# A change to a kernel

A Trainium2 kernel in raw Bass. Each change is traced through the code before it is run; then its result is given, and at the end why.

## The inputs

From the reference program:

~~~python
kernel_name = 'mk_adaln_d2_jaxref_r8_f45a03'
~~~

The reference program's inputs, by name, type and shape:

~~~text
L0_attn_data: float32 [1, 2048, 512]
L0_attn_mask: int32 [512, 512]
L0_attn_weight: float32 [512, 512]
L0_attn_bias: float32 [512]
L0_ffn_gate_w: float32 [1376, 512]
L0_ffn_up_w: float32 [1376, 512]
L0_ffn_down_w: float32 [512, 1376]
L0_ffn_gate_a: float32 [16, 512]
L0_ffn_gate_b: float32 [1376, 16]
L0_ffn_up_a: float32 [16, 512]
L0_ffn_up_b: float32 [1376, 16]
L0_ffn_down_a: float32 [16, 1376]
L0_ffn_down_b: float32 [512, 16]
L0_c: float32 [1, 512]
L0_wmod: float32 [512, 3072]
L1_attn_W_in: float32 [2048, 512]
L1_attn_conv_w: float32 [1024, 4]
L1_attn_conv_b: float32 [1024]
L1_attn_W_x: float32 [64, 1024]
L1_attn_W_dt: float32 [1024, 32]
L1_attn_b_dt: float32 [1024]
L1_attn_A_log: float32 [1024, 16]
L1_attn_D: float32 [1024]
L1_attn_W_out: float32 [512, 1024]
L1_ffn_base_W: float32 [512, 512]
L1_ffn_router_W: float32 [8, 512]
L1_ffn_lora_A: float32 [8, 512, 16]
L1_ffn_lora_B: float32 [8, 16, 512]
L1_c: float32 [1, 512]
L1_wmod: float32 [512, 3072]
~~~

## The kernel

This version passes the check below. Parts that the changes do not touch are left out, as marked.

~~~python
from contextlib import ExitStack
from concourse import mybir
F32 = mybir.dt.float32
F16 = mybir.dt.float16
I32 = mybir.dt.int32
U32 = mybir.dt.uint32
ALU = mybir.AluOpType
ACT = mybir.ActivationFunctionType
X = mybir.AxisListType.X
P = 128
T = 2048
D = 512
KD = D // P
# ... lines 14 to 18 left out
CH = 256
# ... lines 20 to 31 left out
DG = 4
# ... lines 33 to 124 left out
            layer_1(nc, A, x2_dram, bt_dram, out, W, c, sb, ps, sems)
def products(pe, out, left, right, first=True, last=True):
    n = len(left)
    for k, ((lh, ll), (rh, rl)) in enumerate(zip(left, right)):
        pe.matmul(out, lh, rh, start=(first and k == 0), stop=False)
        pe.matmul(out, lh, rl, start=False, stop=False)
        mm = pe.matmul(out, ll, rh, start=False, stop=(last and k == n - 1))
    return mm
def layer_0(nc, A, x2_dram, W, c, sb, ps, sems):
    xa = sb("xa", [P, TT, D], F32, c)
    xb = sb("xb", [P, TT, D], F32, c)
    x1 = sb("x1", [P, TT, D], F32, c)
    x1r = W["x2"]
    scaled = sb("scaled", [P, D], F32, c)
    h1_h, h1_l = W["h_h"], W["h_l"]
    h2_h = sb("h2_h", [P, KD, CH], F16, c)
    h2_l = sb("h2_l", [P, KD, CH], F16, c)
    hid_h = sb("hid_h", [P, KH, CH], F16, c)
    hid_l = sb("hid_l", [P, KH, CH], F16, c)
    RING = 3
    sil = sb("sil", [P, RING, CH], F32, c)
    hT = sb("hT", [P, TT, KD, P], F32, c)
    hid = sb("hid", [P, RING, CH], F32, c)
    stats = sb("stats", [P, TT, 6], F32, c)
    mv = sb("mv", [P, TT, 2], F32, c)
    veps = sb("veps", [P, TT], F32, c)
    rstd = sb("rstd", [P, TT], F32, c)
    wm = sb("wm", [P, KD, D], F32, c)
    stage = sb("stage1", [P, 2048], F32, c)
    bsum = sb("bsum", [P, 2 * DI], F32, c)
    msum = sb("msum1", [P, 2, D], F32, c)
    gate1 = sb("gate1", [P, D], F32, c)
    scale1 = sb("scale1", [P, 2, KD], F32, c)
    shift1 = sb("shift1", [P, 2, KD], F32, c)
    all_one = sb("all_one", [P, 1], F32, c)
    cvec = sb("cvec", [P, 2, KD], F32, c)
    def flat(t):
        return t[:].rearrange("p k n -> p (k n)")
    early = [flat(W[n]).bitcast(F32)[:, j * 2048:(j + 1) * 2048] for n in ("wi_h", "wi_l") for j in range(2)]
    early += [flat(hid_h).bitcast(F32), flat(hid_l).bitcast(F32)]
    wmod = [W["wo"][:, j * KD:(j + 1) * KD] for j in range(2)] + [wm[:]]
    b_f, b_s = bsum[0:6 * LORA, 0:HID], flat(W["ba_h"])[0:6 * LORA, 0:HID]
    a_f, a_s = stage[0:6 * LORA, 0:2 * D], W["lb"][0:6 * LORA, :].bitcast(F16)
    d_f = flat(wm)[0:LK, 0:HID + D]
    da_s, db_s = flat(W["ba_l"])[0:LK, 0:HID], flat(W["ba_h"])[0:LK, HID:HID + D]
    silu_cb = stage[:, 2 * D:3 * D].rearrange("p (k q) -> p k q", k=KD)
    mask_sum, mask_on, blk32 = gate1[:, 0:KD * NB], gate1[:, KD * NB:2 * KD * NB], gate1[:, P:2 * P]
    picked = scaled[:].rearrange("p (m q) -> p m q", q=P)
    ps_t = ps("ps_t", [P, TT, KD, P], c)
    ps_gu = ps("ps_gu", [P, 4, 2, CH], c)
    ps_o = ps("ps_o", [P, TT, D], c)
    S = sems("x_loaded xb_done stats_done aggr_done veps_done rstd_done norm_done hT_done t_mm t_hi t_lo "
             "lin_mm o_used x1_done x1r_done gu_mm sil_done hid_done hid_hi hid_lo down_mm x2_done "
             "wm_loaded wm_used st_loaded st_pre st_hi st_used prep_step prep_sum prep_mm prep_read "
             "cvec_loaded act_begun dve_begun wmod_0 wmod_1 wmod_2 wmod_used mod_done stage_0 stage_1 stage_2 stage_3 stage_4 stage_5 "
             "stage_pre stage_hi stage_lo stage_lo_p lora_loaded lora_hi lora_split lora_mm d_loaded "
             "mask_mm bias_loaded", c)
    wmod_in = (S["wmod_0"], S["wmod_1"], S["wmod_2"])
    stage_in = (S["stage_0"], S["stage_1"], S["stage_2"], S["stage_3"], S["stage_4"], S["stage_5"])
    ps_lora = ps_gu[:, 0:3].rearrange("p m a c -> p (m a c)")
    mod_bank = ps_gu[:, 3].rearrange("p a c -> p (a c)")
# ... lines 186 to 192 stand in the diff
    for k in range(1, KD):
        pieces.append(("gate", k, HID, A["gate_w"][k], W["g_h"][:, k], W["g_l"][:, k]))
    for k in range(KD):
        pieces.append(("up", k, HID, A["up_w"][k], W["u_h"][:, k], W["u_l"][:, k]))
    NP = len(pieces)
    G0, W0P, G1, G2, G3, U0 = range(1, 7)
    SLOT = (0, 1, 2, 3, 4, 5, 0, 1, 2, 3, 0, 1, 2, 3)
    NTH = (1, 1, 1, 1, 1, 1, 2, 2, 2, 2, 3, 3, 3, 3)
    down_tiles = ((0, 4), (4, 8), (8, 10), (10, 11))
    DPAIRS = 6
    def pair(q):
        tiles = (2 * q, 2 * q + 1) if q < DPAIRS - 1 else (2 * q,)
        piece = (0, 0, 1, 1, 2, 3)[q]
        rows = hid_rows(tiles[0])
        at = (tiles[0] - down_tiles[piece][0]) * D
        slot = SLOT[NP + piece]
        return tiles, piece, rows, slice(at, at + len(tiles) * D), early[slot][0:rows, at:at + len(tiles) * D]
    def pair_part(t, q):
        tiles, _, rows, _, _ = pair(q)
        return t[0:rows, tiles[0]:tiles[-1] + 1].rearrange("p k n -> p (k n)")
    def slot_use(n):
        return 16 * NTH[n]
    GU_LAG, HID_LAG = 3, 2
    x_v = A["x"].rearrange("(c t p) d -> c p t d", p=P, t=TT)
    x2_v = x2_dram.rearrange("(c t p) d -> c p t d", p=P, t=TT)
    ga, gb = W["mod0"][:, 0, :], W["mod0"][:, 1, :]
    T1_AFTER, LIN_AFTER, PREP_AT = 4, 7, 8
    LASTK = NCH - 1
    PREP_READS = {0: 2, 1: 1, 2: 1, 3: 2, 4: 2, 5: 1, 6: 1, 7: 2}
    def prep_before(k):
        return sum(PREP_READS[j] for j in range(k))
    block = c.enter_context(nc.Block())
    @block.sync
    def _(sp):
        def mod_0(i):
            if i in (2, 3):
                sp.wait_ge(S["wmod_used"], i - 1)
            elif i == 5:
                sp.wait_ge(S["wmod_used"], 4)
            m = MODS[i]
            sp.dma_start(wmod[MOD_SLOT[i]], A["wmod0"][:, :, m * D:(m + 1) * D]).then_inc(wmod_in[MOD_SLOT[i]], 16)
        def piece(n):
            kind, _, cols, src, _, _ = pieces[n]
            if n >= U0:
                sp.wait_ge(S["stage_lo"], (1, 3, 2, 4)[n - U0])
            dst = early[SLOT[n]][:, 0:cols]
            if kind == "mask":
                dst = dst.bitcast(I32)
            if len(src.shape) == 3:
                dst = dst.rearrange("p (k n) -> p k n", k=src.shape[1])
            sp.dma_start(dst, src).then_inc(stage_in[SLOT[n]], 16)
        def down_piece(j):
            n = NP + j
            sp.wait_ge(*((S["stage_lo_p"], 3 + j) if j < 2 else (S["stage_lo"], 3 + j)))
            a, b = down_tiles[j]
            rows = hid_rows(a)
            src = A["down_w"][a * P:a * P + (b - a - 1) * P + rows, :]
            if b - a > 1:
                sp.dma_start(early[SLOT[n]][:, 0:(b - a) * D].rearrange("p (k n) -> p k n", n=D),
                             src.rearrange("(k p) n -> p k n", p=P)).then_inc(stage_in[SLOT[n]], 16)
# ... lines 253 to 270 left out
        piece(G2)
        piece(G3)
        piece(U0)
        piece(U0 + 1)
        piece(U0 + 2)
        piece(U0 + 3)
        sp.wait_ge(S["wmod_used"], 5)
# ... lines 278 to 296 left out
            if k == 1:
                staged(1, A["W_in"][1], 2 * DI)
                mod_weights(3)
                staged(2, A["W_in"][2], 2 * DI)
            if k == 2:
                staged(3, A["W_in"][3], 2 * DI)
                mod_weights(4)
                staged(4, A["W_out"][:, 0:4], 4 * D)
            if k == 3:
                staged(5, A["W_out"][:, 4:8], 4 * D)
                staged(6, A["base_W"], KD * D)
            if k == 4:
                mod_weights(5)
            if k == 5:
                staged(7, A["router_A"], KD * RA)
                staged(8, A["lora_B"], D)
            if k == 6:
                sp.wait_ge(S["st_used"], 9)
                sp.dma_start(stage[32:34, 0:DI], A["conv_row"].to_broadcast([2, DI])).then_inc(S["st_loaded"], 16)
        def chunk(k):
            sp.wait_ge(S["t_mm"], value(k, 4, 3))
            if k == LASTK:
                sp.wait_ge(W["x2_stored"], 16)
                sp.dma_start(xa[:], x2_v[0]).then_inc(S["x_loaded"], 16)
            else:
                sp.dma_start(xa[:], x_v[k + 1]).then_inc(S["x_loaded"], 16)
        def store(k):
            sp.wait_ge(S["x2_done"], value(k, TT, 1))
            sp.dma_start(x2_v[k], x1r[:]).then_inc(W["x2_stored"], 16)
        chunk(0)
        down_piece(2)
        down_piece(3)
        sp.wait_ge(S["lora_split"], 4)
        sp.wait_ge(S["lora_hi"], 4)
        mod_weights(0)
        sp.wait_ge(S["wmod_used"], len(MODS))
        staged(0, A["W_in"][0], 2 * DI)
        prep(0)
        store(0)
        sp.dma_start(W["wx"][:], A["W_x"]).then_inc(W["wx_loaded"], 16)
        sp.dma_start(W["taps"][:], A["conv"]).then_inc(W["wx_loaded"], 16)
        sp.dma_start(W["d_vec"][:], A["D"]).then_inc(W["wx_loaded"], 16)
        sp.dma_start(W["expert"][:], A["expert"]).then_inc(W["wx_loaded"], 16)
        for k in range(1, LASTK):
            chunk(k)
            prep(k)
            store(k)
        chunk(LASTK)
        store(LASTK)
        sp.wait_ge(W["wx_loaded"], 16 * 4)
    @block.tensor
    def _(pe):
        pe.wait_ge(W["const_loaded"], 32)
        def turn(e):
            for t in range(TT):
                pe.wait_ge(S["norm_done"], e * TT + (t + 1))
                pe.wait_ge(S["t_lo"], e * TT + (t + 1))
                if e > 2:
                    pe.wait_ge(S["prep_read"], prep_before((e - 1) // 2))
                elif e:
                    pe.wait_ge(S["mod_done"], (0, 5, 6)[e])
# ... lines 358 to 369 stand in the diff
            if MODS[i] in (2, 5):
# ... lines 371 to 380 stand in the diff
            if n == G0:
                pe.wait_ge(S["lora_split"], 2)
                pe.wait_ge(S["lora_hi"], 2)
            elif n == G1:
                pe.wait_ge(S["stage_pre"], G0)
            else:
                pe.wait_ge(S["stage_pre"], n - 1)
            at = (D if kind == "up" else 0) + no * P
            for a in range(0, HID, D):
                b = min(HID, a + D)
                mm = pe.matmul(ps_lora[:, a:b], a_s[:, at:at + P], b_s[:, a:b], start=True, stop=True)
            mm.then_inc(S["lora_mm"], 1)
        def down_lora(q):
            tiles, _, rows, _, _ = pair(q)
            if q == 0:
                pe.wait_ge(S["lora_split"], 4)
                pe.wait_ge(S["lora_hi"], 4)
                pe.wait_ge(S["o_used"], TT)
            else:
                pe.wait_ge(S["stage_pre"], NP - 1 + q)
            for j, k in enumerate(tiles):
                mm = pe.matmul(ps_o[0:rows, j], da_s[:, k * P:k * P + rows], db_s, start=True, stop=True)
            mm.then_inc(S["lora_mm"], 1)
        def linear(n, first):
            for t in range(TT):
                pe.wait_ge(S["t_lo"], n * (2 * TT) + (TT + TT))
                if not first:
                    pe.wait_ge(S["o_used"], n * (2 * TT) + (t - 3))
                tok = slice(t * P, (t + 1) * P)
                products(pe, ps_o[:, t], [(h1_h[:, k, tok], h1_l[:, k, tok]) for k in range(KD)],
                         [(W["w0_h"][:, k], W["w0_l"][:, k]) for k in range(KD)]).then_inc(S["lin_mm"], 1)
        def gate_up(k, m):
            rows = hid_rows(m)
            cols = slice(m * P, m * P + rows)
            if m == 0:
                pe.wait_ge(S["t_lo"], k * (2 * TT) + (TT + 2 * TT))
            pe.wait_ge(S["hid_done"], k * KH + (m + 1))
            dst = ps_gu[0:rows, m % 4]
            right = [(h2_h[:, i], h2_l[:, i]) for i in range(KD)]
            products(pe, dst[:, 0], [(W["g_h"][:, i, cols], W["g_l"][:, i, cols]) for i in range(KD)], right)
            products(pe, dst[:, 1], [(W["u_h"][:, i, cols], W["u_l"][:, i, cols]) for i in range(KD)], right)\
                .then_inc(S["gu_mm"], 1)
        def prep(k):
            srcs = {0: (msum[:, 0], msum[:, 1]), 1: (msum[:, 0],), 2: (msum[:, 0],), 3: (bsum[:, 0:D], bsum[:, D:2 * D]),
                    4: (msum[:, 0], msum[:, 1]), 5: (msum[:, 0],), 6: (msum[:, 1, 0:RA],),
                    7: (bsum[:, 2 * D:3 * D], bsum[:, 3 * D:])}[k]
            pe.wait_ge(S["prep_sum"], prep_before(min(k, LASTK - 1) + 1))
            pe.wait_ge(W["mhalf_set"], 4)
            pe.wait_ge(*((S["t_lo"], (2 * NCH + 2) * TT) if k == LASTK else (S["hT_done"], (2 * k + 3) * TT)))
            for t, src in enumerate(srcs):
                dst = ps_t[:, t].rearrange("p k q -> p (k q)")[:, 0:src.shape[-1]]
                pe.matmul(dst, all_one[:].to_broadcast([P, P]), src, start=True, stop=True).then_inc(S["prep_mm"], 1)
        def down(k, t, last):
            early = KH - 3
            pe.wait_ge(S["hid_lo"], k * KH + (early + HID_LAG))
            pe.wait_ge(S["o_used"], k * (2 * TT) + ((1 if last else 3) + t))
            tok = slice(t * P, (t + 1) * P)
            left = [(hid_h[0:hid_rows(m), m, tok], hid_l[0:hid_rows(m), m, tok]) for m in range(KH)]
            right = [(W["d_h"][0:hid_rows(m), m], W["d_l"][0:hid_rows(m), m]) for m in range(KH)]
            products(pe, ps_o[:, t], left[:early], right[:early], True, False)
            for m in range(early, KH):
                pe.wait_ge(S["hid_lo"], k * KH + (m + 1 + HID_LAG))
                mm = products(pe, ps_o[:, t], left[m:m + 1], right[m:m + 1], False, m == KH - 1)
            mm.then_inc(S["down_mm"], 1)
        pe.wait_ge(S["act_begun"], 1)
        modulation(0)
        turn(0)
        lora(G0)
        modulation(1)
        pe.wait_ge(S["dve_begun"], 2)
        pe.matmul(ps_o[:, 0, 0:KD * NB], blk32, mask_sum, start=True, stop=True).then_inc(S["mask_mm"], 1)
        lora(G1)
        modulation(2)
# ... lines 454 to 465 stand in the diff
        for k in range(NCH):
            last = k == LASTK
            for m in range(KH):
                gate_up(k, m)
                if k == 0 and 0 < m <= DPAIRS:
                    down_lora(m - 1)
                if m == T1_AFTER:
                    turn(k * 2 + 2)
                if m == LIN_AFTER and not last:
                    if k == 0:
                        pe.wait_ge(S["stage_pre"], NP - 1 + DPAIRS)
                    linear(k + 1, False)
                if m == PREP_AT:
                    prep(k)
            if k == 0:
                pe.wait_ge(S["stage_lo_p"], 4 + DPAIRS)
            down(k, 0, last)
            if not last:
                turn(k * 2 + 3)
            down(k, 1, last)
    @block.scalar
    def _(act):
        def high(e, ln, dst):
            for t in range(TT):
                act.wait_ge(S["t_mm"], e * TT + (t + 1))
                act.wait_ge(S["t_lo"], e * TT + (t + 1))
                for k in range(KD):
                    op = nc.scalar.activation(hT[:, t, k], ps_t[:, t, k], ACT.Identity, scale=W["scale0"][:, ln, k:k + 1],
                                              bias=W["shift0"][:, ln, k:k + 1])
                op.then_inc(S["hT_done"], 1)
            for t in range(TT):
                act.wait_ge(S["hT_done"], e * TT + (t + 1))
                nc.scalar.activation(dst[:, :, t * P:(t + 1) * P], hT[:, t], ACT.Copy).then_inc(S["t_hi"], 1)
        def high_plain(e, dst):
            for t in range(TT):
                act.wait_ge(S["t_mm"], e * TT + (t + 1))
                act.wait_ge(S["t_lo"], e * TT + (t + 1))
                nc.scalar.activation(dst[:, :, t * P:(t + 1) * P], ps_t[:, t], ACT.Copy).then_inc(S["t_hi"], 1)
        def silu(k, m):
            rows = hid_rows(m)
            act.wait_ge(S["gu_mm"], value(k, KH, m))
            act.wait_ge(S["hid_done"], k * KH + (m + GU_LAG - HID_LAG + 1))
            nc.scalar.activation(sil[0:rows, m % RING], ps_gu[0:rows, m % 4, 0], ACT.Silu, scale=1.0 / WS)\
              .then_inc(S["sil_done"], 1)
        def hidden_high(k, m):
            rows = hid_rows(m)
            act.wait_ge(S["hid_done"], k * KH + (m + GU_LAG + 1))
            if m == 0:
                act.wait_ge(S["down_mm"], k * TT + TT)
            nc.scalar.activation(hid_h[0:rows, m], hid[0:rows, m % RING], ACT.Copy).then_inc(S["hid_hi"], 1)
        def win_high(j):
            act.wait_ge(S["st_loaded"], 16 * (j + 1))
            act.wait_ge(S["prep_read"], prep_before(1))
            nc.scalar.activation(W["wi_h"][:, j], stage[:], ACT.Identity, scale=scale1[:, 0, j:j + 1]).then_inc(S["st_hi"], 1)
        def base_high():
            act.wait_ge(S["st_pre"], 1)
            for j in range(KD):
                op = nc.scalar.activation(W["ba_h"][:, j], stage[:, j * D:(j + 1) * D], ACT.Identity, scale=scale1[:, 1, j:j + 1])
            op.then_inc(S["st_hi"], 1)
        def router_high():
            act.wait_ge(S["st_loaded"], 16 * 8)
            for j in range(KD):
                op = nc.scalar.activation(W["ra_h"][:, j], stage[:, j * RA:(j + 1) * RA], ACT.Identity, scale=scale1[:, 1, j:j + 1])
            op.then_inc(S["st_hi"], 1)
        def prep(k, m):
            if k in (1, 2) and m in (2, 7):
                win_high(2 * (k - 1) + (m == 7))
            if k == 5 and m == 3:
                base_high()
            if k == 5 and m == 7:
                router_high()
        def gate_ups(k, last):
            for m in range(KH):
                silu(k, m)
                if m:
                    hidden_high(k, m - 1)
                if k == 0 and 1 < m <= DPAIRS + 1:
                    act.wait_ge(S["stage_pre"], NP - 2 + m)
                    nc.scalar.activation(pair_part(W["d_h"], m - 2), pair(m - 2)[4], ACT.Copy).then_inc(S["stage_hi"], 1)
                if m == T1_AFTER:
                    if last:
                        high_plain(k * 2 + 2, h1_h)
                    else:
                        high(k * 2 + 2, 0, h1_h)
                prep(k, m)
            hidden_high(k, KH - 1)
        def high_part(n):
            act.wait_ge(S["stage_pre"], n)
            _, _, cols, _, hi, _ = pieces[n]
            nc.scalar.activation(hi, early[SLOT[n]][:, 0:cols], ACT.Copy).then_inc(S["stage_hi"], 1)
        act.wait_ge(S["cvec_loaded"], 16)
        nc.scalar.activation(W["silu_c"][:], cvec[:], ACT.Silu).then_inc(S["act_begun"], 1)
        act.wait_ge(S["x_loaded"], 16)
        nc.scalar.activation(xb[:], xa[:], ACT.Copy).then_inc(S["act_begun"], 1)
        act.wait_ge(S["lora_loaded"], 32)
        nc.scalar.activation(a_s, a_f, ACT.Copy, scale=LS).then_inc(S["lora_hi"], 1)
        nc.scalar.activation(b_s, b_f, ACT.Copy, scale=LS).then_inc(S["lora_hi"], 1)
        act.wait_ge(S["mod_done"], 2)
# ... lines 564 to 572 stand in the diff
        nc.scalar.activation(db_s, d_f[:, HID:], ACT.Copy, scale=LS).then_inc(S["lora_hi"], 1)
        for k in range(LASTK):
            gate_ups(k, False)
            high(k * 2 + 3, 1, h2_h)
        gate_ups(LASTK, True)
    @block.gpsimd
    def _(pool):
        nc.gpsimd.memset(W["mhalf"][:, 0:3 * TT], -0.5).then_inc(W["mhalf_set"], 1)
        nc.gpsimd.memset(W["mhalf"][:, 3 * TT:], -1.0).then_inc(W["mhalf_set"], 1)
        nc.gpsimd.memset(W["epsilon"][:], LN_EPS).then_inc(W["mhalf_set"], 1)
        nc.gpsimd.memset(all_one[:], 1.0).then_inc(W["mhalf_set"], 1)
        pool.wait_ge(W["mhalf_set"], 4)
        pool.sem_inc(S["hid_lo"], HID_LAG)
        def low_part(n):
            pool.wait_ge(S["stage_hi"], n)
            _, _, cols, _, hi, lo = pieces[n]
            nc.gpsimd.tensor_tensor(lo, early[SLOT[n]][:, 0:cols], hi, ALU.subtract).then_inc(S["stage_lo_p"], 1)
        def down_low(q):
            pool.wait_ge(S["stage_hi"], NP + q)
            nc.gpsimd.tensor_tensor(pair_part(W["d_l"], q), pair(q)[4], pair_part(W["d_h"], q), ALU.subtract).then_inc(S["stage_lo_p"], 1)
        def add_bias(n):
            pool.wait_ge(S["x_loaded"], n * 16 + 16)
            pool.wait_ge(S["x1_done"], n * TT)
            nc.gpsimd.tensor_tensor(xb[:], xa[:], W["ga_bias"][:].unsqueeze(1).to_broadcast([P, TT, D]), ALU.add)\
              .then_inc(S["xb_done"], 1)
        def inv_std(e):
            pool.wait_ge(S["aggr_done"], e * TT + TT)
            nc.gpsimd.tensor_tensor(veps[:], mv[:, :, 1], W["epsilon"][:], ALU.add).then_inc(S["veps_done"], 1)
            pool.wait_ge(S["veps_done"], e + 1)
            nc.gpsimd.tensor_tensor(rstd[:], veps[:], W["mhalf"][:, 0:TT], ALU.pow).then_inc(S["rstd_done"], 1)
        def hidden_low(k, m):
            rows = hid_rows(m)
            pool.wait_ge(S["hid_hi"], value(k, KH, m))
            nc.gpsimd.tensor_tensor(hid_l[0:rows, m], hid[0:rows, m % RING], hid_h[0:rows, m], ALU.subtract)\
              .then_inc(S["hid_lo"], 1)
        def keep_x1(n, first):
            pool.wait_ge(S["x1_done"], n * TT + TT)
            if not first:
                pool.wait_ge(W["x2_stored"], n * 16)
            pool.sem_inc(W["met_pool"], 1)
            nc.gpsimd.tensor_copy(x1r[:], x1[:]).then_inc(S["x1r_done"], 1)
        inv_std(0)
        inv_std(1)
        for n in (G2, G3, U0, U0 + 1):
            low_part(n)
        keep_x1(0, True)
        for k in range(LASTK):
            for m in range(KH):
                hidden_low(k, m)
                if k == 0 and 3 <= m < DPAIRS + 3:
                    down_low(m - 3)
                if m == 0:
                    add_bias(k + 1)
                    inv_std(k * 2 + 2)
                if m == LIN_AFTER:
                    inv_std(k * 2 + 3)
            keep_x1(k + 1, False)
        for m in range(KH):
            hidden_low(LASTK, m)
            if m == 0:
                inv_std(LASTK * 2 + 2)
    @block.vector
    def _(dve):
# ... lines 636 to 650 left out
        def low(e, hi, lo, src):
            for t in range(TT):
                tok = slice(t * P, (t + 1) * P)
                dve.wait_ge(S["t_hi"], e * TT + (t + 1))
                nc.vector.tensor_tensor(lo[:, :, tok], src[:, t], hi[:, :, tok], ALU.subtract).then_inc(S["t_lo"], 1)
# ... lines 656 to 661 left out
        def add_linear(n, first):
            for t in range(TT):
                dve.wait_ge(S["lin_mm"], n * TT + (t + 1))
                nc.vector.tensor_tensor(scaled[:], ps_o[:, t], ga, ALU.mult).then_inc(S["o_used"], 1)
# ... lines 666 to 673 left out
        def add_swiglu(k, t, last):
            dve.wait_ge(S["down_mm"], k * TT + (t + 1 + TT))
            nc.vector.tensor_tensor(scaled[:], ps_o[:, t], gb, ALU.mult).then_inc(S["o_used"], 1)
# ... lines 677 to 687 left out
        def weighted_sum(dst, parts, cols):
            op = nc.vector.tensor_scalar(dst, parts[0], cols[0], None, ALU.mult)
            for part, col in zip(parts[1:], cols[1:]):
                stepped(op)
                op = nc.vector.scalar_tensor_tensor(dst, part, col, dst, ALU.mult, ALU.add)
# ... lines 693 to 753 left out
        def split_low(no, high, low, w):
            dve.wait_ge(S["st_hi"], no)
            for k in range(KD):
                op = nc.vector.scalar_tensor_tensor(low[:, k], stage[:, k * w:(k + 1) * w], scale1[:, 1, k:k + 1], high[:, k],
# ... lines 758 to 765 left out
            dve.wait_ge(S["prep_mm"], reads[0])
            dve.wait_ge(W["sel_set"], 5)
            split_row(dst, ps_t[lo:lo + 2, 0].rearrange("p k q -> p (k q)")[:, 0:w], scaled[lo:lo + 2].bitcast(F16)[:, 0:w])
            dve.sem_inc(S["prep_read"], 1)
        def prep(k, m):
            if k == 0:
                if m == 3:
                    mod_sum(0, 0)
                if m == 6:
                    mod_sum(1, 1)
                if m == 10:
                    adaln(0, 0)
                    adaln(1, 1)
            if k in (1, 2):
                if m == 2:
                    mod_sum(k + 1, 0)
                if m in (3, 9):
                    win_low(2 * (k - 1) + (m == 9))
                if m in (5, 10):
                    win_bias(2 * (k - 1) + (m == 10))
                if m == 10:
                    adaln(k + 1, 0)
            if k == 3:
                if m in (3, 9):
                    wout(m // 9)
                if m == 10:
                    in_bias()
            if k == 4:
                if m == 2:
                    mod_sum(4, 0)
                if m == 6:
                    mod_sum(5, 1)
                if m == 10:
                    adaln(4, 0)
                    adaln(5, 1)
            if k == 5:
                if m == 2:
                    base_times()
                if m == 5:
                    split_low(KD + 1, W["ba_h"], W["ba_l"], D)
                if m == 6:
                    row_sum(msum[:, 0], D)
                if m == 9:
                    split_low(KD + 2, W["ra_h"], W["ra_l"], RA)
                if m == 10:
                    row_sum(msum[:, 1, 0:RA], RA)
                    row_bias(W["bb"], 64, D)
            if k == 6:
                if m == 3:
                    dve.wait_ge(S["st_loaded"], 16 * 9)
                    stepped(nc.vector.scalar_tensor_tensor(W["lb"][:], stage[:, 0:D], 2.0 * WS, gate1[:], ALU.mult, ALU.mult))
                    dve.sem_inc(S["st_used"], 1)
                if m == 10:
                    row_bias(W["rb"], 64, RA)
            if k == 7 and m == 3:
                dve.wait_ge(S["st_loaded"], 16 * 10)
                split_row(W["cb"], stage[32:34, 0:DI], scaled[32:34].bitcast(F16), 0.5)
            if k == 7 and m == 6:
                dve.wait_ge(W["wx_loaded"], 16 * 4)
                stepped(nc.vector.tensor_scalar(W["taps"][:], W["taps"][:], 0.5, None, ALU.mult))
            if k == 7 and m == 10:
# ... lines 827 to 833 stand in the diff
                stepped(nc.vector.tensor_scalar(scaled[:], src, 0.0, 2.0, ALU.is_ge, ALU.mult))
                stepped(nc.vector.tensor_copy(dst, src))
                stepped(nc.vector.scalar_tensor_tensor(dst, dst, -1.0, dst, ALU.mult, ALU.max))
                stepped(nc.vector.tensor_scalar(dst, dst, 0.25, 1.0 / WS, ALU.max, ALU.mult))
                stepped(nc.vector.scalar_tensor_tensor(dst, scaled[:], 1.0, dst, ALU.subtract, ALU.mult))
            else:
                dst = (W["shift0"], W["scale0"])[m % 3][:, m // 3]
                stepped(nc.vector.tensor_scalar(dst, src[:, 0:KD], 1.0 if m % 3 else 0.0, None, ALU.add))
            dve.sem_inc(S["mod_done"], 1)
        def lora_low(no, low, src):
            dve.wait_ge(S["lora_hi"], no)
            nc.vector.scalar_tensor_tensor(low, src, LS, low, ALU.mult, ALU.subtract).then_inc(S["lora_split"], 1)
        def add_lora(n):
            dve.wait_ge(stage_in[SLOT[n]], slot_use(n))
            dve.wait_ge(S["lora_mm"], n if n == G0 else n - 1)
            st = early[SLOT[n]][:, 0:HID]
            nc.vector.scalar_tensor_tensor(st, st, WS, ps_lora[:, 0:HID], ALU.mult, ALU.add).then_inc(S["stage_pre"], 1)
        def low_part(n):
            dve.wait_ge(S["stage_hi"], n)
            _, _, cols, _, hi, lo = pieces[n]
            nc.vector.tensor_tensor(lo, early[SLOT[n]][:, 0:cols], hi, ALU.subtract).then_inc(S["stage_lo"], 1)
        def add_down_lora(q):
            tiles, piece, rows, _, st = pair(q)
            n = NP + piece
            dve.wait_ge(stage_in[SLOT[n]], slot_use(n))
            dve.wait_ge(S["lora_mm"], 2 * KD + q + 1)
            nc.vector.scalar_tensor_tensor(st, st, WS, ps_o[0:rows, 0:len(tiles)].rearrange("p t n -> p (t n)"), ALU.mult, ALU.add)\
              .then_inc(S["stage_pre"], 1)
        nc.vector.memset(W["sel"][:].bitcast(F32), 0.0).then_inc(W["sel_set"], 1)
        nc.vector.memset(W["rows"][:].bitcast(F32), 0.0).then_inc(W["sel_set"], 1)
        dve.wait_ge(W["sel_set"], 2)
        for j in range(3):
            nc.vector.memset(W["sel"][32 * j:32 * j + 2, j * CH:min((j + 1) * CH, 2 * CH + P)], 1.0).then_inc(W["sel_set"], 1)
        dve.wait_ge(S["act_begun"], 1)
        nc.vector.tensor_copy(silu_cb, W["silu_c"][:, 0, :].unsqueeze(2).to_broadcast([P, KD, P])).then_inc(S["dve_begun"], 1)
        dve.wait_ge(S["x_loaded"], 16)
        statistics(0, xa)
        dve.wait_ge(S["act_begun"], 2)
        normalise(0, xa)
        lora_low(1, a_s[4 * LORA:6 * LORA, :], a_f[4 * LORA:6 * LORA, :])
        lora_low(2, b_s[2 * LORA:4 * LORA, :], b_f[2 * LORA:4 * LORA, :])
        adaln_0(0)
        dve.wait_ge(stage_in[0], 16)
        nc.vector.tensor_reduce(mask_sum, early[0].bitcast(I32).rearrange("p (b w) -> p b w", w=32), X, ALU.add).then_inc(S["dve_begun"], 1)
        adaln_0(1)
        dve.wait_ge(S["mask_mm"], 1)
        nc.vector.tensor_scalar(mask_on, ps_o[:, 0, 0:KD * NB], 0.0, None, ALU.is_gt).then_inc(S["dve_begun"], 1)
        dve.wait_ge(S["dve_begun"], 3)
        dve.sem_inc(S["stage_lo"], 1)
        add_lora(G0)
        dve.wait_ge(stage_in[W0P], 16)
        blocks = early[W0P].rearrange("p (b w) -> p b w", w=32)
        nc.vector.scalar_tensor_tensor(blocks, blocks, WS, mask_on.unsqueeze(2).to_broadcast([P, KD * NB, 32]), ALU.mult, ALU.mult)\
          .then_inc(S["stage_pre"], 1)
        low(0, h1_h, h1_l, hT)
        add_lora(G1)
# ... lines 890 to 913 stand in the diff
            for m in range(KH):
                hidden(k, m)
                if k == 0 and m == 0:
                    dve.wait_ge(S["d_loaded"], 16)
                    lora_low(3, da_s[4 * LORA:5 * LORA, :], d_f[4 * LORA:5 * LORA, 0:HID])
                    lora_low(4, db_s[2 * LORA:3 * LORA, :], d_f[2 * LORA:3 * LORA, HID:])
                if k == 0 and 0 < m <= DPAIRS:
                    add_down_lora(m - 1)
                if k == 0 and m == 2:
                    adaln_0(5)
                if m == 0:
                    dve.wait_ge(S["x_loaded"], (k + 1) * 16 + 16)
                    statistics(k * 2 + 2, xa)
                if m == 1:
                    if not last:
                        dve.wait_ge(S["xb_done"], k + 2)
                    normalise(k * 2 + 2, xa)
                if m == T1_AFTER:
                    low(k * 2 + 2, h1_h, h1_l, ps_t if last else hT)
                if m == LIN_AFTER and not last:
                    add_linear(k + 1, False)
                    statistics(k * 2 + 3, x1)
                if m == LIN_AFTER + 1 and not last:
                    normalise(k * 2 + 3, x1)
                prep(k, m)
            add_swiglu(k, 0, last)
            if not last:
                low(k * 2 + 3, h2_h, h2_l, hT)
            add_swiglu(k, 1, last)
def layer_1(nc, A, x2_dram, bt_dram, out, W, c, sb, ps, sems):
    xa = sb("xn", [P, TT, D], F32, c)
    x3, h3_h, h3_l = W["x2"], W["h_h"], W["h_l"]
    taps, d_vec, expert = W["taps"], W["d_vec"], W["expert"]
    a_neg = sb("a_neg", [P, KI, NS], F32, c)
    diag_t = sb("diag_t", [P, KI, TAPS, P], F32, c)
    w_dt = sb("w_dt", [P, DI], F32, c)
    hist = sb("hist", [P, KI, TAPS - 1], F32, c)
    xw = sb("xw", [P, 2, TAPS - 1 + CH], F32, c)
    th = sb("th", [P, 2, CH], F32, c)
    u = sb("u", [P, KI, CH], F32, c)
    RING = 4
    h4_h = sb("h4_h", [P, KD, CH], F16, c)
    h4_l = sb("h4_l", [P, KD, CH], F16, c)
    ssn = sb("ssn", [P, TT, RDT + 2 * NS], F32, c)
    c_cur = sb("c_cur", [P, TT, NS], F32, c)
    msq = sb("msq", [P, TT, 3], F32, c)
    mse = sb("mse", [P, TT, 3], F32, c)
    rms = sb("rms", [P, TT, 3], F32, c)
    tsb = sb("tsb", [P, CH], F32, c)
    b_all = sb("b_all", [P, NS, CH], F32, c)
    c_all = sb("c_all", [P, KC, CH], F32, c)
    ab = sb("ab", [P, KI, CH], F32, c)
    relu = sb("relu", [P, DG, CH], F32, c)
    dt = sb("dt", [P, KI, CH], F32, c)
    dtu = sb("dtu", [P, DG, CH], F32, c)
    sg = sb("sg", [P, KI, CH], F32, c)
    dbu = sb("dbu", [P, AHEAD, DG, CH], F32, c)
    h = sb("h", [P, RING, DG, CH], F32, c)
    carry = sb("carry", [P, STEPS, DG], F32, c)
    decay0 = sb("decay0", [P, KI, NS], F32, c)
    fold = sb("fold", [P, STEPS, DG], F32, c)
# ... lines 975 to 1006 left out
    ps_o = ps("ps_o1", [P, D], c)
    S = sems("w1_loaded begun made diag_more aneg_done "
             "xa_loaded x3_loaded nms_a nms_b aggr_a veps_a rstd_a nm_a nmr_a norm_a "
             "stats_b aggr_b veps_b rstd_b nm_b nmr_b norm_b "
             "t3_mm t3_hi t3_lo gate_mm gate_th gate_sg x_mm xw_done conv_pe tanh_done u_done wx_mm ss_in ss_mm pad_done "
             "sq_done ms_done me_done rms_done ssn_done tsb_mm tsb_done bt_stored b_0 b_1 b_2 b_3 "
             "du_done dt_mm dt_abs dt_exp dt_ln dt_done dtu_done c_done "
# ... lines 1014 to 1053 left out
    def gate_bank(m, first):
        if first and m in (2, 3):
            return (ps_o, ps_s)[m - 2][:, 0:CH]
# ... lines 1057 to 1059 left out
    def base_bank(t):
        return ps_s if t else ps_o
    def mid_bank(n):
        return ps_s[:, 0:TT * P] if n is None else ps_m[:, 0, 0:TT * P]
    def wx_bank(first):
        return (ps_o if first else ps_m[:, 1])[0:RDT + 2 * NS, 0:CH]
# ... lines 1066 to 1127 left out
    def _(pe):
# ... lines 1129 to 1145 left out
        def turn_in_b(p, t):
            pe.wait_ge(*((S["t4_lo"], p * TT + 1) if t else (S["x3_done"], p * TT + TT)))
            turn_in(p, t, ps_o, S["t4_mm"], S["norm_b"])
# ... lines 1149 to 1155 left out
        def x_tile(n, m, first):
            if m == 0 and not first:
                pe.wait_ge(S["t3_lo"], n * TT)
            if first:
                if m in (2, 7):
                    take_s(S["u_done"], m + 1)
                elif m > 4:
                    pe.wait_ge(S["u_done"], m - 4)
            elif m < 2:
# ... lines 1165 to 1173 left out
        def gate_tile(n, m, first=False):
# ... lines 1175 to 1177 left out
            elif m == 0:
                pe.wait_ge(S["u_done"], n * KI + (KI - 1))
            elif m == 2:
                pe.wait_ge(S["dt_abs"], n * KI + KI)
            elif m == 4:
# ... lines 1183 to 1185 left out
            elif m == 6:
# ... lines 1187 to 1224 left out
        def convolve(n, m, first=False):
# ... lines 1226 to 1228 left out
            elif n == 1 and m == 1:
# ... lines 1230 to 1273 left out
        def out_projection(p, q, first=False):
            t, part = q // 4, q % 4
            if t == 0:
                pe.wait_ge(S["y_done"], value(p, KI // 2, part))
# ... lines 1278 to 1282 left out
            for k in (2 * part, 2 * part + 1):
                mm = pe.matmul(ps_o[:], y[:, k, tok], W["wo"][:, k], start=(k == 0), stop=(k == KI - 1))
            if part == 3:
                mm.then_inc(S["wo_mm"], 1)
        def out_projection_last(part, t):
            if part == 0 and t == 0:
                pe.wait_ge(S["gate_sg"], NCH * KI)
            if t == 0 or part > 1:
                pe.wait_ge(S["y_done"], value(LASTC, KI // 2, part))
            tok = slice(t * P, (t + 1) * P)
            for k in (2 * part, 2 * part + 1):
                mm = pe.matmul(ps_m[:, t], y[:, k, tok], W["wo"][:, k], start=(k == 0), stop=(k == KI - 1))
            if part == 3:
# ... lines 1296 to 1306 left out
        def router(p, last=False):
            for t in range(TT):
# ... lines 1309 to 1313 left out
                products(pe, ps_o[:, t * RA:(t + 1) * RA], [(h4_h[:, k, tok], h4_l[:, k, tok]) for k in range(KD)],
                         [(W["ra_h"][:, k], W["ra_l"][:, k]) for k in range(KD)], True, False)
                mm = pe.matmul(ps_o[:, t * RA:(t + 1) * RA], W["sel"][:, 2 * CH:], W["rows"][:, D:D + RA], start=False, stop=True)
# ... lines 1317 to 1326 left out
        def experts(p, q):
            t, part = q // 2, q % 2
# ... lines 1329 to 1331 left out
            if part == 0:
# ... lines 1333 to 1344 left out
        def lora(p, t):
            pe.wait_ge(S["mid_in"], p + 1)
            pe.matmul(base_bank(t)[:], mid_t[:, t], W["lb"][:], start=False, stop=True).then_inc(S["base_mm"], 1)
        def iteration(i, p, n, first, second):
            for s in range(STEPS):
# ... lines 1350 to 1352 left out
                elif st == JOIN_AT + 2:
                    turn_h(i, s - 1)
                elif st > JOIN_AT + 2:
# ... lines 1356 to 1359 left out
                elif s == 0:
# ... lines 1361 to 1375 left out
                for t in at_slot(T4_AT, s) if p is not None else ():
                    take_high(p, t, ps_o, h4_h, S["t4_hi"], S["t4_mm"])
# ... lines 1378 to 1418 left out
                if p is not None:
# ... lines 1420 to 1423 left out
                    for t in (LB_LAST if n is None else LB_AT).get(s, ()):
                        lora(p, t)
# ... lines 1426 to 1428 left out
                elif s in WO_LAST:
# ... lines 1430 to 1474 left out
        for part, t in ((2, 0), (2, 1), (3, 0), (3, 1)):
            out_projection_last(part, t)
# ... lines 1477 to 1481 left out
    def _(act):
        def exps(i, s, first):
# ... lines 1484 to 1488 left out
            for half in range(2):
                if not (first and s == 0):
                    act.wait_ge(S["scan_half"], i * (2 * STEPS) + (2 * s + half - 1))
                if half:
                    if s:
                        keep_state(i, s - 1)
                    elif not first:
# ... lines 1496 to 1535 left out
        def low(done, t, mm, lo, dst, src):
            act.wait_ge(mm, done)
            nc.scalar.activation(dst[:, :, t * P:(t + 1) * P], src.rearrange("p (k q) -> p k q", k=KD), ACT.Copy)\
              .then_inc(lo, 1)
# ... lines 1540 to 1543 left out
        def x_in(n, m, first):
# ... lines 1545 to 1547 left out
            elif m > 1:
# ... lines 1549 to 1556 left out
        def x_tanh(n, m, first):
            if not first:
                act.wait_ge(S["conv_pe"], value(n, KI, m))
            elif on_dve(m):
# ... lines 1561 to 1617 left out
        def router_in(p):
            act.wait_ge(S["ra_mm"], p + 1)
            nc.scalar.activation(rl[:].rearrange("p t w -> p (t w)"), ps_o[:, 0:TT * RA], ACT.Copy, scale=1.0 / WS)\
# ... lines 1621 to 1652 left out
        def others(i, p, n, first, s):
# ... lines 1654 to 1684 left out
            if n is not None:
                for t in T3_AT.get(s, ()):
                    high((n - 1) * 4 + t + 1, t, S["t3_mm"], S["t3_hi"], h3_h, t3_bank(t))
                for t in at_slot(T3_AT, s):
                    low((n - 1) * 4 + t + 3, t, S["t3_mm"], S["t3_lo"], h3_l, t3_bank(t))
# ... lines 1690 to 1701 left out
            if p is not None:
                for t in T4_AT.get(s, ()):
                    high(p * 4 + 2 * t + 1, t, S["t4_mm"], S["t4_hi"], h4_h, ps_o[:])
                for t in at_slot(T4_AT, s):
                    low(p * 4 + 2 * t + 2, t, S["t4_mm"], S["t4_lo"], h4_l, ps_o[:])
# ... lines 1707 to 1931 left out
    def _(dve):
        def scans(i, s, first):
            dve.wait_ge(S["dbu_done"], value(i, STEPS, s))
            if not (first and s < RING):
# ... lines 1936 to 1940 left out
                elif on_pool(old):
# ... lines 1942 to 1951 left out
        def add_state(i, s):
            g, st, use = s // NS, s % NS, use_of_step(s)
            for t in range(TT):
                dve.wait_ge(S["hT_done"], turned_at(i, use, t))
                part = acc[:, t, g * DG * P:(g + 1) * DG * P]
# ... lines 1957 to 1961 left out
                op = nc.vector.scalar_tensor_tensor(part, ps_h[:, t], c_t, part, ALU.mult, ALU.add)
                op.then_inc(S["hT_used"], 1)
        def low(n, t, hi, lo, src, dst, bank):
            dve.wait_ge(hi, n * TT + (t + 1))
            tok = slice(t * P, (t + 1) * P)
            nc.vector.tensor_tensor(dst[:, :, tok], bank.rearrange("p (k q) -> p k q", k=KD), src[:, :, tok],
                                    ALU.subtract).then_inc(lo, 1)
# ... lines 1969 to 2043 left out
        def add_out_projection(p, t):
            dve.wait_ge(S["wo_mm"], value(p, TT, t))
            dve.wait_ge(S["x3_loaded"], p * 16 + 16)
            nc.vector.scalar_tensor_tensor(x3[:, t], ps_o[:], 1.0, x3[:, t], ALU.mult, ALU.add,
# ... lines 2048 to 2057 left out
        def iteration(i, p, n, first, second):
            for s in range(STEPS):
# ... lines 2060 to 2070 left out
                elif (st == 0 or st > JOIN_AT + 2) and not (first and s == 0):
# ... lines 2072 to 2139 left out
        for t in range(TT):
            low(LASTC, t, S["t4_hi"], S["t4_lo"], h4_h, h4_l, ps_h[:, t])
# ... lines 2142 to 2196 left out
~~~

## The check

Each version is built for the chip and then run in the instruction-level simulator with its race detector on. The run must end, and the outputs must be finite and agree with the reference within bounds. A version can fail by a data race, a semaphore race, a deadlock, NaN or inf, wrong values, a read of memory that it has not written, or a refusal by the build. The simulator fills memory that was never written with NaN and refuses most reads of bytes that still belong to an earlier tile.

## Change 1, to the kernel above

~~~diff
--- before.py
+++ after.py
@@ -186,7 +186,7 @@
     MODS = (1, 0, 2, 4, 3, 5)
     MOD_SLOT = (0, 1, 0, 1, 2, 1)
     turn_bank = [ps_t[:, t].rearrange("p k q -> p (k q)") for t in range(TT)]
-    mod_at = (mod_bank, ps_o[:, 1], turn_bank[1], mod_bank, mod_bank, turn_bank[0])
+    mod_at = (mod_bank, ps_o[:, 1], turn_bank[1], mod_bank, mod_bank[:, KD:], turn_bank[0])
     pieces = [("mask", 0, KD * D, A["mask"], None, None),
               ("gate", 0, HID, A["gate_w"][0], W["g_h"][:, 0], W["g_l"][:, 0]),
               ("w0", 0, KD * D, A["w0"], flat(W["w0_h"]), flat(W["w0_l"]))]
@@ -358,12 +358,10 @@
                 for k in range(KD):
                     tr = pe.transpose(ps_t[:, t, k], xa[:, t, k * P:(k + 1) * P], W["ident"][:])
                 tr.then_inc(S["t_mm"], 1)
-        def modulation(i):
+        def modulation(i, part=range(KD)):
             pe.wait_ge(wmod_in[MOD_SLOT[i]], 16 * (i // 2 + 1 if i % 2 else i // 2 % 2 + 1))
             if i == 2:
                 pe.wait_ge(S["hT_done"], TT)
-            elif i in (3, 4):
-                pe.wait_ge(S["mod_done"], i)
             elif i == 5:
                 pe.wait_ge(S["hT_done"], 2 * TT)
             w = wmod[MOD_SLOT[i]]
@@ -371,10 +369,12 @@
                 for k in range(KD):
                     mm = pe.matmul(mod_at[i], silu_cb[:, k, :], w[:, k], start=(k == 0), stop=(k == KD - 1))
             else:
-                for q in range(KD):
+                for q in part:
                     for k in range(KD):
                         mm = pe.matmul(mod_at[i][:, q:q + 1], w[:, k, q * P:(q + 1) * P], W["silu_c"][:, 0, k:k + 1],
                                        start=(k == 0), stop=(k == KD - 1))
+                if KD - 1 not in part:
+                    return
             mm.then_inc(S["wmod_used"], 1)
         def lora(n):
             kind, no, _, _, _, _ = pieces[n]
@@ -454,12 +454,16 @@
         lora(G2)
         pe.wait_ge(S["stage_lo"], 2)
         linear(0, True)
-        modulation(3)
         lora(G3)
-        modulation(4)
+        modulation(3, range(0, 2))
+        lora(U0)
+        modulation(3, range(2, KD))
+        modulation(4, range(0, 2))
+        lora(U0 + 1)
+        modulation(4, range(2, KD))
+        lora(U0 + 2)
         turn(1)
-        for n in range(U0, NP):
-            lora(n)
+        lora(U0 + 3)
         modulation(5)
         pe.wait_ge(S["stage_lo"], 6)
         pe.wait_ge(S["stage_lo_p"], 4)
@@ -564,9 +568,11 @@
         high(0, 0, h1_h)
         for n in range(G0, U0):
             high_part(n)
+        for n in range(U0, U0 + 2):
+            high_part(n)
         act.wait_ge(S["mod_done"], 5)
         high(1, 1, h2_h)
-        for n in range(U0, NP):
+        for n in range(U0 + 2, NP):
             high_part(n)
         act.wait_ge(S["d_loaded"], 16)
         nc.scalar.activation(da_s, d_f[:, 0:HID], ACT.Copy, scale=LS).then_inc(S["lora_hi"], 1)
@@ -827,7 +833,7 @@
                 gate_bias()
         def adaln_0(i):
             m = MODS[i]
-            dve.wait_ge(S["wmod_used"], i + 1)
+            dve.wait_ge(S["wmod_used"], 5 if i == 3 else i + 1)
             src = mod_at[i]
             if m in (2, 5):
                 dst = W["mod0"][:, m // 3, :]
@@ -890,24 +896,24 @@
         low_part(W0P)
         low_part(G0)
         low_part(G1)
+        add_lora(G2)
         adaln_0(2)
+        add_lora(G3)
         dve.wait_ge(S["bias_loaded"], 16)
         nc.vector.scalar_tensor_tensor(W["ga_bias"][:], W["mod0"][:, 0, :], WS, W["ga_bias"][:], ALU.mult, ALU.mult).then_inc(W["bias_done"], 1)
         dve.wait_ge(W["bias_done"], 1)
         nc.vector.tensor_tensor(xb[:], xb[:], W["ga_bias"][:].unsqueeze(1).to_broadcast([P, TT, D]), ALU.add).then_inc(S["xb_done"], 1)
         add_linear(0, True)
+        add_lora(U0)
         statistics(1, x1)
-        add_lora(G2)
+        add_lora(U0 + 1)
         normalise(1, x1)
         adaln_0(3)
-        add_lora(G3)
         adaln_0(4)
-        add_lora(U0)
-        add_lora(U0 + 1)
         add_lora(U0 + 2)
-        low(1, h2_h, h2_l, hT)
         add_lora(U0 + 3)
         low_part(U0 + 2)
+        low(1, h2_h, h2_l, hT)
         low_part(U0 + 3)
         for k in range(NCH):
             last = k == LASTK
~~~

### Trace

1. Hunks in order.
   - `mod_at[4]` moves from `mod_bank` to `mod_bank[:, KD:]`. That is bank 3 of `ps_gu`, columns 4 on.
   - `modulation` gains `part`, loses the `mod_done` waits for i = 3 and 4, and returns without an increment if q = 3 is absent.
   - The PE order is now lora(G3), mod 3 q0-1, lora(U0), mod 3 q2-3, mod 4 q0-1, lora(U0+1), mod 4 q2-3, lora(U0+2), turn(1), lora(U0+3).
   - ACT runs `high_part` for 6 and 7 before `high(1)`.
   - `adaln_0(3)` waits for `wmod_used` 5.
   - DVE moves `add_lora` of G2 to U0+1 earlier, and `low(1)` after `low_part(U0+2)`.

2. Shapes. `mod_bank` is 2 x 256 = 512 fp32 columns, one bank. Mod 3 writes columns 0-3, and mod 4 writes columns 0-3 of the shifted view, which are 4-7. `MODS[3]` is 4 and `MODS[4]` is 3, so both take the else branch with `mod_at[i][:, q:q + 1]`, and DVE reads `src[:, 0:KD]`. Both views are wide enough.

3. Does a start flag of mod 4 harm the sums of mod 3? The Trainium skill's PSUM page says that a first matmul clears bits over the bank, not data. Each column q finishes its four k steps before the next q starts. `part` splits between columns, never inside one. The loras in between write `ps_lora`, banks 0 to 2. No open group is cut, so the values survive.

4. Is the count right? `range(0, 2)` lacks 3 and returns without an increment. `range(2, KD)` has 3 and increments once. `wmod_used` still goes 1, 2, 3, 4 (mod 3), 5 (mod 4). Matmuls complete in program order by the TensorE page, so 5 covers all columns of both.

5. Removed wait `mod_done` 3. Mod 3 overwrites `mod_bank` columns 0-3, which `adaln_0(0)` reads. PE has passed `linear(0, True)` by then, which waits `t_lo` >= 0 + TT + TT = 4. `turn(0)` needs `t_lo` 2 before any `low`, so 2 is the seed, and 4 means that both parts of `low(0)` have finished. PE also waited `stage_lo` 2, from `low_part(W0P)`. Both come after `adaln_0(0)` on DVE, whose operations go through `stepped` before `mod_done`. That read is ordered.

6. Removed wait `mod_done` 4. It kept PE writes of mod 4 off the bank that `adaln_0(3)` reads. Disjoint columns alone would not prevent a bank collision. `adaln_0(3)` now waits `5 if i == 3`, and `adaln_0(4)` waits 5 too. Both reads follow the last write of mod 4. The next PE write of bank 3 is `gate_up(0, 3)`, after `turn(1)`, which waits `mod_done` 5. No overlap on that bank.

7. `ps_lora` is a single buffer. Matmul counts: G0 1, G1 2, G2 3, G3 4, U0 5, then 6, 7, 8. `add_lora(n)` waits n - 1 beyond G0. `stage_pre` order on DVE: G0 1, W0P 2, G1 3, G2 4, G3 5, U0 6, then 7, 8, 9. Beyond G1, `lora(n)` waits n - 1: U0 waits 5, U0+3 waits 8. Each write follows the preceding read and each read its own write. The increment order did not change, so the `high_part(n)` waits still name the right piece.

8. Can these orders block each other?
   - PE `lora(G2)` needs `stage_pre` 3, given before `add_lora(G2)`. `linear(0)` needs `stage_lo` 2, also earlier on DVE.
   - DVE `add_lora(G2)` gives 4. `adaln_0(2)` needs `wmod_used` 3, from `modulation(2)` before `lora(G2)`.
   - PE `lora(G3)` follows `linear(0)` and gives `lora_mm` 4, then DVE gives 5. `add_linear(0)` needs `lin_mm`, already issued on PE.
   - PE `lora(U0)` with 5 gives `lora_mm` 5, DVE `add_lora(U0)` gives 6. `lora(U0+1)` takes 6 and `add_lora(U0+1)` gives 7.
   - PE finishes mod 4 with no DVE dependence. DVE passes `normalise(1)`, then `adaln_0(3)` and `adaln_0(4)` raise `mod_done` to 5.
   - `lora(U0+2)` takes 7, `add_lora(U0+2)` gives 8. `turn(1)` has `mod_done` 5 and the norms. `lora(U0+3)` takes 8.

9. Does `low_part(U0 + 2)` before `low(1)` close a ring? It needs `stage_hi` 8, which ACT gives after `high(1)`. `high(1)` needs `t_mm` from `turn(1)`, `mod_done` 5, and `t_lo` >= 2 + t + 1, at most 4, which `low(0)` gave. None needs `low(1)`. The two early high parts need `stage_pre` 6 and 7, both before `adaln_0(3)` on DVE. `modulation(5)` needs `hT_done` 4, from ACT. No ring.

10. Does a later `low(1)` expose `hT` or `h2_h`? The next writer of `hT` is `high(2)`, guarded by `t_lo` 5 and 6. `gate_up(0, 0)` waits `t_lo` 6, the end of `low(1)`. Both are guarded.

11. SP against the new PE order. Now mod 3 cannot end before `stage_pre` 5, so it needs pieces G2 and G3 loaded; mod 4 needs `stage_pre` 6, so also U0. The printed order has G2, G3, U0 to U0+3, then `sp.wait_ge(S["wmod_used"], 5)`. Waits 1, 3, 2, 4 on `stage_lo` come from the mask sum, `low_part(G0)`, W0P and G1, all before `add_lora(G2)`. That part is live.

12. The place of `mod_0(5)`, which waits `wmod_used` 4, is left out. If it stood ahead of `piece(G3)`, SP would wait for mod 3, mod 3 for `add_lora(G3)`, and that for the G3 load: a hang. The printed lines do not show it there, so this stays a residual risk. `mod_0(3)` waits only 2, and `mod_0(4)` waits nothing.

13. Slots. U0 reuses slot 0 with target 32 after `stage_lo` 1; U0+2 reuses slot 2 after W0P. `down_piece(2)` waits `stage_lo` 5, which is still `low_part(U0+2)`, since DVE increments keep the order W0P, G0, G1, U0+2, U0+3. Down piece 0 waits `stage_lo_p` 3, Pool's third, U0. All match.

14. Final readers. PE waits `stage_lo` 6 and `stage_lo_p` 4 before the gate loop, covering all split w0, gate and up weights and the last read of `ps_lora`. The `wm` reload waits 5, after the last read by mod 4.

15. Weighing. No race, wrong index or broken count emerges from the printed lines. The riskiest new access is the DVE read of `mod_bank` for mod 3 while mod 4 writes the same bank, closed by `5 if i == 3`. The unseen place of `mod_0(5)` is the one way left to a hang. The forecast is a pass.

Verdict before the run: it passes the check (chance of passing: 84 in 100).

### Result

The version passed the check. It also gave the right result on a Trainium2 chip.

## Why change 1 passed

A near version deadlocked:

~~~text
DeadlockException: Deadlock detected!
simulate(): machine quiescent with 25 timeline(s) still parked — deadlock:
  core 0 I-231: parked on SemWait { wait: SyncWait { sync_type: semaphore, id: 155, ant_name: Some("stage_pre"), wait_mode: sem_ge_imm, wait_value: Some(3), wait_reg: None }, receive_overhead_ns: 29 }
  core 0 I-3649: parked on SemWait { wait: SyncWait { sync_type: semaphore, id: 155, ant_name: Some("stage_pre"), wait_mode: sem_ge_imm, wait_value: Some(3), wait_reg: None }, receive_overhead_ns: 8 }
[cut]
~~~

From that version to this one:

~~~diff
--- before.py
+++ after.py
@@ -892,13 +892,12 @@
         nc.vector.scalar_tensor_tensor(blocks, blocks, WS, mask_on.unsqueeze(2).to_broadcast([P, KD * NB, 32]), ALU.mult, ALU.mult)\
           .then_inc(S["stage_pre"], 1)
-        add_lora(G2)
         low(0, h1_h, h1_l, hT)
-        add_lora(G3)
         add_lora(G1)
         low_part(W0P)
         low_part(G0)
         low_part(G1)
+        add_lora(G2)
         adaln_0(2)
-        add_lora(U0)
+        add_lora(G3)
         dve.wait_ge(S["bias_loaded"], 16)
         nc.vector.scalar_tensor_tensor(W["ga_bias"][:], W["mod0"][:, 0, :], WS, W["ga_bias"][:], ALU.mult, ALU.mult).then_inc(W["bias_done"], 1)
@@ -906,4 +905,5 @@
         nc.vector.tensor_tensor(xb[:], xb[:], W["ga_bias"][:].unsqueeze(1).to_broadcast([P, TT, D]), ALU.add).then_inc(S["xb_done"], 1)
         add_linear(0, True)
+        add_lora(U0)
         statistics(1, x1)
         add_lora(U0 + 1)
~~~

The weak point is the ring between `lora(n)` on PE and `add_lora(n)` on DVE over the single `ps_lora`. For the pieces after G1, PE waits `pe.wait_ge(S["stage_pre"], n - 1)`, and DVE waits `dve.wait_ge(S["lora_mm"], n if n == G0 else n - 1)`. So the DVE calls must stand in piece order, and this rule comes from the code. G2 is 4: `lora(G2)` needs `stage_pre` 3, given by `add_lora(G1)`, and it gives the `lora_mm` 3 that `add_lora(G2)` needs. Here `add_lora(G1)` comes first on DVE.

The near version put `add_lora(G2)` ahead of `add_lora(G1)`. `stage_pre` stood at 2, from G0 and W0P. DVE waited for `lora_mm` 3, while PE waited for `stage_pre` 3. Both printed waits ask for `stage_pre` 3. The likely pair is `lora(G2)` on PE and `high_part(G1)` on ACT, because the message names no engine.

The other new overlap is mod 3 beside mod 4 in one PSUM bank. It holds through disjoint columns and through `5 if i == 3`, which delays the DVE read until mod 4 has ended. That guard was not tested by the near run.

The trace in hindsight. The forecast was right. Steps 7 and 8 decided it: the counts 1 to 8 of `lora_mm` and 1 to 9 of `stage_pre`, and "PE `lora(G2)` needs `stage_pre` 3, given before `add_lora(G2)`", which is exactly the order that the near version broke. Steps 4 and 6 closed the shared bank. Step 5 inferred the seed 2 of `t_lo` from `turn(0)`, since its increment is not printed. Step 12 rested on left-out lines: the place of `mod_0(5)`. The pass settles that SP does not hang there.

To carry over. When calls of a two-engine handshake over one buffer are moved, write down for each call the count it needs and the call that gives it, and check that the giver stands earlier on its own queue.
